# A change to a kernel

A Trainium2 kernel in Tile for eight cores. Each change is traced through the code before it is run; then its result is given, and at the end why.

## The reference

~~~python
import numpy as np
import jax
import jax.numpy as jnp
def _softmax(x, axis=-1):
    return jax.nn.softmax(x, axis=axis)
def _gelu(x):
    return jax.nn.gelu(x, approximate=True)
def _silu(x):
    return jax.nn.silu(x)
def _sigmoid(x):
    return jax.nn.sigmoid(x)
def _layernorm(x, axis=-1, eps=1e-05):
    m = jnp.mean(x, axis=axis, keepdims=True)
    v = jnp.var(x, axis=axis, keepdims=True)
    return (x - m) / jnp.sqrt(v + eps)
def _scatter_add(tgt, idx, src, axis=0):
    return tgt.at[idx].add(src)
def _segment_sum(src, seg, n):
    return jax.ops.segment_sum(src, seg, n)
kernel_name = 'mk_adj_preln_d2_adj_r2_2010b6'
def setup_float32(seed: int=0):
    np.random.seed(seed)
    _w = jnp.asarray
    def _rec_inputs():
        import jax
        import jax.numpy as jnp
        _gk = jax.random.key(0)
        x = -0.000929 + 1 * jax.random.normal(jax.random.fold_in(_gk, 1), (8192, 64), jnp.float32)
        _a = jax.random.bernoulli(jax.random.fold_in(_gk, 2), 0.000244141, (8192, 8192))
        _a = jnp.logical_or(_a, jnp.swapaxes(_a, -1, -2))
        _a = jnp.logical_or(_a, jnp.eye(8192, dtype=bool))
        _af = _a.astype(jnp.float32)
        _af = _af * jax.random.uniform(jax.random.fold_in(_gk, 3), (8192, 8192), jnp.float32, 0.05, 1)
        adj = _af
        return (x, adj)
    x, adj = _rec_inputs()
    def _L0_gnn_setup():
        import jax, jax.numpy as jnp
        import numpy as np
        P_DROP = 0.1
        key = jax.random.key(0)
        k1, k2, k3 = jax.random.split(key, 3)
        N, D = (8192, 64)
        x = jax.random.normal(k1, (N, D), dtype=jnp.float32)
        adj = jax.random.uniform(k2, (N, N), dtype=jnp.float32)
        u = jax.random.uniform(k3, (N, D), dtype=jnp.float32)
        return {'x': x, 'adj': adj, 'u': u}
    _L0_gnn_all = _L0_gnn_setup()
    _L0_gnn_in = {k: v for k, v in _L0_gnn_all.items() if k in ('u',)}
    del _L0_gnn_all
    def _L1_gnn_setup():
        import jax, jax.numpy as jnp
        import numpy as np
        N = 8192
        F_IN = 64
        F_OUT = 64
        key = jax.random.key(0)
        k1, k2, k3 = jax.random.split(key, 3)
        inp = jax.random.normal(k1, (N, F_IN), dtype=jnp.float32)
        adj = jax.random.uniform(k2, (N, N), dtype=jnp.float32)
        limit = np.sqrt(6.0 / (F_IN + F_OUT)).astype(np.float32)
        W = jax.random.uniform(k3, (F_IN, F_OUT), dtype=jnp.float32, minval=-limit, maxval=limit)
        b = jnp.zeros((F_OUT,), dtype=jnp.float32)
        return {'input': inp, 'adj': adj, 'W': W, 'b': b}
    _L1_gnn_all = _L1_gnn_setup()
    _L1_gnn_in = {k: v for k, v in _L1_gnn_all.items() if k in ('W', 'b')}
    del _L1_gnn_all
    return {'x': x, 'adj': adj, 'L0_gnn_u': _L0_gnn_in['u'], 'L1_gnn_W': _L1_gnn_in['W'], 'L1_gnn_b': _L1_gnn_in['b']}
def reference_float32(x, adj, L0_gnn_u, L1_gnn_W, L1_gnn_b):
    import jax
    import jax.numpy as jnp
    def _L0_gnn_ref(x, adj, u):
        import jax, jax.numpy as jnp
        import numpy as np
        P_DROP = 0.1
        keep = (u >= P_DROP).astype(x.dtype)
        x_drop = x * keep / (1.0 - P_DROP)
        return jnp.matmul(adj, x_drop)
    def _L1_gnn_ref(input, adj, W, b):
        import jax, jax.numpy as jnp
        import numpy as np
        N = 8192
        F_IN = 64
        F_OUT = 64
        h = input @ W
        out = adj @ h + b
        return out
    h = jnp.maximum(_layernorm(x, axis=-1), 0.0)
    x = x + _L0_gnn_ref(h, adj, L0_gnn_u)
    h = jnp.maximum(_layernorm(x, axis=-1), 0.0)
    x = x + _L1_gnn_ref(h, adj, L1_gnn_W, L1_gnn_b)
    return x
_drawn_inputs = setup_float32
def setup_float32(seed=0):
    import zlib
    import numpy as np
    out = dict(_drawn_inputs(seed))
    spreads = {'L1_gnn_b': (0.0, 0.1)}
    factors = {}
    for name, (base, spread) in spreads.items():
        noise = np.random.default_rng([zlib.crc32(name.encode()), seed]).standard_normal(out[name].shape)
        drawn = base * np.exp(spread * noise) if base else spread * noise
        out[name] = jnp.asarray(drawn.astype(out[name].dtype))
    for name, factor in factors.items():
        out[name] = (out[name] * factor).astype(out[name].dtype)
    return out
def setup_inputs():
    return {k: jnp.asarray(v).astype(jnp.bfloat16) for k, v in setup_float32(0).items()}
def reference(**inputs):
    out = reference_float32(**{k: v.astype(jnp.float32) for k, v in inputs.items()})
    return jax.tree.map(lambda v: v.astype(jnp.bfloat16), out)
~~~

## The kernel

This version passes the check below.

~~~python
from concourse import mybir
F32 = mybir.dt.float32
BF16 = mybir.dt.bfloat16
ALU = mybir.AluOpType
AX = mybir.AxisListType
ACTF = mybir.ActivationFunctionType
ALL = [list(range(8))]
def input_shard_spec():
    return {}
LAST = ((0, 3), (3, 2), (5, 2), (7, 1))
def plan():
    MM, HALF, FLIP = 34, 3200, 602
    flips, t, free = {}, 2500, 8300
    for c in range(8):
        t += 2900 if c == 1 else 364 if c > 1 else 0
        for R0, n in ((0, 4), (4, 4)) if c < 7 else LAST:
            t += HALF * n // 4
            free = max(free + (900 if R0 == 0 and 0 < c < 7 else 0), t + 1000)
            for R in range(R0, R0 + n):
                free += FLIP
                flips[c, R] = free
    last = t
    cuts = lambda c: ((0, 4), (4, 2), (6, 1), (7, 1)) if c < 7 else ((0, 3), (3, 2), (5, 1), (6, 1), (7, 1))
    ready = {("l1", c, R0, n): max(13200, flips[c, R0 + n - 1] + 180) for c in range(8) for R0, n in cuts(c)}
    cost = lambda op: {"l1": op[-1] * 8 * MM, "l2": 4 * MM}.get(op[0], 120)
    rank = lambda op: (0,) if op[0] in ("turn", "project") else (1, op[1], op[2]) if op[0] == "l1" else (2, op[2], op[1], op[3]) if op[2] < 6 else (2, 6 + op[1] // 4, op[2], op[1])
    now, order = 0, []
    while ready:
        able = [op for op in ready if ready[op] <= now]
        if not able:
            now = min(ready.values())
            continue
        op = min(able, key=rank)
        del ready[op]
        order.append(op)
        now += cost(op)
        if op[0] == "l1" and op[2] + op[3] == 8:
            ready["turn", op[1]] = now + (900 if op[1] != 6 else 1250)
        elif op[0] == "turn":
            ready["project", op[1]] = now + 330
        elif op[0] == "project":
            j = op[1]
            sent = now + 700
            seen = sent + 1100 + (min(3600, last - sent) if sent < last else 0)
            for i in range(8):
                for h in range(2):
                    ready["l2", i, j, h] = max(seen, flips[i, 4 * h + 3] + 180)
    return order
def kernel(tc, ins, outs):
    import concourse.bass as bass
    from concourse.masks import make_identity
    nc = tc.nc
    x, adj, u = ins["x"], ins["adj"], ins["L0_gnn_u"]
    W, b = ins["L1_gnn_W"], ins["L1_gnn_b"]
    out = outs[0]
    D = 64
    with (
        tc.sbuf_pool(name="const", bufs=1) as const,
        tc.sbuf_pool(name="nat", bufs=3) as natp,
        tc.sbuf_pool(name="tail", bufs=1) as tailp,
        tc.sbuf_pool(name="work", bufs=2) as work,
        tc.sbuf_pool(name="once", bufs=1) as once,
        tc.psum_pool(name="pl", bufs=2) as pl,
        tc.psum_pool(name="pa", bufs=1) as pap,
    ):
        xs = const.tile([128, 8, D], BF16, name="xs")
        us = const.tile([128, 8, D], BF16, name="us")
        ws = const.tile([D, D], BF16, name="ws")
        bs = const.tile([128, D], BF16, name="bs")
        identb = const.tile([128, 128], BF16, name="identb")
        adjT = [const.tile([128, 8, 4, 256], BF16, name=f"adjT{c}") for c in range(8)]
        h1m = const.tile([128, 8 * D], BF16, name="h1m")
        h1a = const.tile([128, 8, 8 * D], BF16, name="h1a")
        g2m = [const.tile([128, D], BF16, name=f"g2m{c}") for c in range(8)]
        g2a = [const.tile([128, 8, D], BF16, name=f"g2a{c}") for c in range(8)]
        om = [const.tile([128, 2 * D], BF16, name=f"om{g}") for g in range(4)]
        oa = [const.tile([128, 8, 4 * D], BF16, name=f"oa{g}") for g in range(2)]
        x1 = const.tile([128, 8, D], F32, name="x1")
        mhalf = const.tile([128, 1], F32, name="mhalf")
        eps = const.tile([128, 1], F32, name="eps")
        acc2 = [pap.tile([128, 2, D], F32, name=f"acc2{g}") for g in range(4)]
        with tc.collective(
            replica_groups=ALL, shared_outs=[h1a[:]] + [g[:] for g in g2a] + [o[:] for o in oa], sems=11
        ) as cc:
            sems = list(cc.sems)
            def send(dst, src, k):
                cc.remote_dma_broadcast_einops(dst[:], src[:], remote_sem=sems[k], repeat="R p f -> S p R f")
            pid = nc.partition_id()
            nc.gpsimd.memset(eps[:], 1e-5)
            nc.gpsimd.memset(mhalf[:], -0.5)
            make_identity(nc, identb[:])
            def alloc(c, h):
                if c < 7:
                    return [(4 * h, 4, natp.tile([128, 4, 1024], BF16, name="nat"))]
                return [(R, n, tailp.tile([128, 4, 256 * n], BF16, name=f"tail{R}")) for R, n in (LAST[:2], LAST[2:])[h]]
            rows = adj[:, :].rearrange("(s R i c) (a j) -> c a R i s j", s=4, R=8, i=32, c=8, a=4)
            def load(c, tiles, order=(0, 2, 1, 3)):
                for R, n, nat in tiles:
                    for a in order:
                        lo = 256 * R
                        nc.sync.dma_start(out=nat[32 * a:32 * a + 32], in_=rows[c, a, bass.ds(pid, 1), :, :, lo:lo + 256 * n].rearrange("R i s j -> (R i) s j"))
            def flip(c, tiles):
                tf = adjT[c][:].rearrange("p R t i -> p (R t i)").bitcast(F32).rearrange("p (R t s i) -> p R t s i", R=8, t=4, s=4)
                for R0, n, nat in tiles:
                    natf = nat[:].bitcast(F32).rearrange("p s (R j t) -> p R t s j", R=n, t=4)
                    for R in range(n):
                        nc.vector.transpose(out=tf[:, R0 + R], in_=natf[:, R])
            def l1(c, acc, R0, n):
                for R in range(R0, R0 + n):
                    for cj in range(8):
                        t, r = cj // 2, cj % 2
                        lhsT = adjT[c][:, R, t, :].rearrange("p (i r) -> p r i", r=2)[:, r, :]
                        nc.tensor.matmul(acc[:], lhsT, h1a[:, R, cj * D:cj * D + D], start=False, stop=(R == 7 and cj == 7))
            started = [False] * 4
            def l2(i, j, h):
                t, r = j // 2, j % 2
                for R in range(4 * h, 4 * h + 4):
                    lhsT = adjT[i][:, R, t, :].rearrange("p (i r) -> p r i", r=2)[:, r, :]
                    nc.tensor.matmul(acc2[i // 2][:, i % 2, :], lhsT, g2a[j][:, R, :], start=not started[i // 2], stop=(j == 7 and R == 7), skip_group_check=True)
                    started[i // 2] = True
            def h1():
                st = work.tile([128, 8, 6], F32, name="st8")
                mv = work.tile([128, 8, 2], F32, name="mv8")
                rs = work.tile([128, 8], F32, name="rs8")
                xc = once.tile([128, 8, D], F32, name="xc")
                keep = once.tile([128, 8, D], BF16, name="keep")
                nc.gpsimd.tensor_scalar(out=keep[:], in0=us[:], scalar1=0.1, scalar2=None, op0=ALU.is_ge)
                for c in range(8):
                    nc.vector.bn_stats(out=st[:, c, :], in_=xs[:, c, :])
                for c in range(8):
                    nc.vector.bn_aggr(out=mv[:, c, :], in_=st[:, c, :])
                nc.scalar.activation(rs[:], mv[:, :, 1], ACTF.Sqrt, bias=eps[:])
                nc.vector.tensor_tensor(out=xc[:], in0=xs[:], in1=mv[:, :, 0:1].to_broadcast([128, 8, D]), op=ALU.subtract)
                nc.vector.scalar_tensor_tensor(out=xc[:], in0=xc[:], scalar=0.0, in1=keep[:], op0=ALU.max, op1=ALU.mult)
                nc.vector.tensor_scalar_mul(rs[:], rs[:], 0.9)
                nc.vector.reciprocal(rs[:], rs[:])
                nc.vector.tensor_tensor(out=h1m[:].rearrange("p (c d) -> p c d", d=D), in0=xc[:], in1=rs[:].unsqueeze(2).to_broadcast([128, 8, D]), op=ALU.mult)
                return h1m
            def send_h1():
                send(h1a, h1m, 0)
                cc.wait_inc(sems[0], 16, acquire=[h1a[:]])
            def ln(c, acc):
                hc = work.tile([128, D], BF16, name="hc")
                rs = work.tile([128, 1], F32, name="rs")
                if c == 6:
                    sm = work.tile([128, 1], F32, name="sm")
                    sq = work.tile([128, D], F32, name="sq")
                    v = work.tile([128, 1], F32, name="v")
                    nc.scalar.activation(x1[:, c, :], acc[:], ACTF.Copy, accum_out=sm[:])
                    nc.gpsimd.tensor_scalar(out=sm[:], in0=sm[:], scalar1=-1.0 / D, scalar2=None, op0=ALU.mult)
                    nc.scalar.activation(hc[:], acc[:], ACTF.Relu, bias=sm[:])
                    nc.scalar.activation(sq[:], acc[:], ACTF.Square, bias=sm[:], accum_out=v[:])
                    nc.gpsimd.tensor_scalar(out=v[:], in0=v[:], scalar1=1.0 / D, scalar2=1e-5, op0=ALU.mult, op1=ALU.add)
                    nc.gpsimd.tensor_tensor(out=rs[:], in0=v[:], in1=mhalf[:], op=ALU.pow)
                    return hc, rs
                nm = work.tile([128, 1], F32, name="nm")
                sc = work.tile([128, D], F32, name="sc")
                st = work.tile([128, 6], F32, name="st")
                mv = work.tile([128, 2], F32, name="mv")
                nc.vector.tensor_scalar(out=sc[:], in0=acc[:], scalar1=-1.0 / D, scalar2=None, op0=ALU.mult, op1=ALU.add, accum_out=nm[:])
                nc.vector.tensor_scalar(out=hc[:], in0=acc[:], scalar1=nm[:], scalar2=0.0, op0=ALU.add, op1=ALU.max)
                nc.vector.bn_stats(out=st[:], in_=acc[:])
                nc.vector.bn_aggr(out=mv[:], in_=st[:])
                nc.vector.tensor_scalar(out=rs[:], in0=mv[:, 1:2], scalar1=1e-5, scalar2=None, op0=ALU.add)
                nc.vector.reciprocal(rs[:], rs[:])
                return hc, rs
            def turn(hc):
                pT = pap.tile([D, 128], BF16, name="pT")
                nc.tensor.transpose(pT[:], hc[:], identb[:])
                hT = work.tile([D, 128], BF16, name="hT")
                nc.scalar.copy(hT[:], pT[:])
                return hT
            def rest(c, acc, rs):
                if c != 6:
                    nc.scalar.activation(rs[:], rs[:], ACTF.Sqrt)
            def project(c, acc, hT, rs):
                pg = pap.tile([128, D], F32, name="pg")
                nc.tensor.matmul(pg[:], hT[:], ws[:], start=True, stop=True)
                nc.scalar.mul(g2m[c][:], pg[:], rs[:])
                send(g2a[c], g2m[c], 1 + c)
                cc.wait_inc(sems[1 + c], 16, acquire=[g2a[c][:]])
                if c != 6:
                    nc.scalar.copy(x1[:, c, :], acc[:])
                nc.gpsimd.tensor_tensor(out=x1[:, c, :], in0=x1[:, c, :], in1=bs[:], op=ALU.add)
            E = mybir.EngineType
            with tc.manual_schedule(engines={E.PE, E.DVE, E.Activation, E.Pool, E.SP}):
                halves = [(c, h) for c in range(8) for h in range(2)]
                nats = {}
                def take():
                    if halves:
                        c, h = halves.pop(0)
                        nats[c, h] = alloc(c, h)
                        return c, nats[c, h]
                def fetch():
                    if (p := take()):
                        load(*p)
                first = take()
                load(*first, order=(0,))
                rows8 = lambda t, p: t[:, :].rearrange("(s R i c) d -> R s i (c d)", s=4, R=8, c=8)[bass.ds(p, 1)].rearrange("R s i f -> (R s) i f")
                nc.sync.dma_start(out=xs[:].rearrange("p c d -> p (c d)"), in_=rows8(x, pid))
                nc.scalar.dma_start(out=us[:].rearrange("p c d -> p (c d)"), in_=rows8(u, pid))
                load(*first, order=(2, 1, 3))
                fetch()
                h1()
                gate = take()
                nc.vector.memset(gate[1][0][2][:, 0, 0:2], 0.0)
                send_h1()
                load(*gate)
                nc.scalar.dma_start(out=ws[:], in_=W[:, :])
                nc.scalar.dma_start(out=bs[:], in_=b[None, :].to_broadcast([128, D]))
                accs, hcs, hTs = {}, {}, {}
                flipped = {}
                for op in plan():
                    kind, c = op[0], op[1]
                    if kind == "l1":
                        R0, n = op[2:]
                        if R0 == 0:
                            accs[c] = pl.tile([128, D], F32, name="acc")
                            nc.tensor.matmul(accs[c][:], identb[:], xs[:, c, :], start=True, stop=False)
                        while flipped.get(c, 0) < R0 + n:
                            h = 0 if c not in flipped else 1
                            flip(c, nats[c, h])
                            flipped[c] = sum(nats[c, h][-1][:2])
                            fetch()
                        l1(c, accs[c], R0, n)
                        if R0 + n == 8:
                            hcs[c] = ln(c, accs[c])
                    elif kind == "turn":
                        hTs[c] = turn(hcs[c][0])
                        rest(c, accs[c], hcs[c][1])
                    elif kind == "project":
                        project(c, accs[c], hTs[c], hcs[c][1])
                    else:
                        l2(*op[1:])
                        if op[2] == 7 and op[3] == 1 and c % 2 == 1:
                            g = c // 2
                            nc.vector.tensor_tensor(out=om[g][:].rearrange("p (c d) -> p c d", d=D), in0=acc2[g][:], in1=x1[:, c - 1:c + 1, :], op=ALU.add)
                            slot = oa[g // 2][:, :, 2 * D * (g % 2):2 * D * (g % 2) + 2 * D]
                            send(slot, om[g], 9 + g // 2)
                            if g % 2 == 1:
                                cc.wait_inc(sems[9 + g // 2], 32, acquire=[oa[g // 2][:]])
                ov = out[:, :].rearrange("(s R i g c) d -> g s i R (c d)", s=4, R=8, g=2, c=4)
                with tc.If(pid == 0):
                    for g in range(2):
                        for a in range(4):
                            (nc.sync if a % 2 == 0 else nc.scalar).dma_start(out=ov[g, a], in_=oa[g][32 * a:32 * a + 32])
~~~

## The check

Each version is built for the chip and then run in the instruction-level simulator with its race detector on. The run must end, and the outputs must be finite and agree with the reference within bounds. A version can fail by a data race, a semaphore race, a deadlock, NaN or inf, wrong values, a read of memory that it has not written, or a refusal by the build. The simulator fills memory that was never written with NaN and refuses most reads of bytes that still belong to an earlier tile. Tile gives a tile its slot at its first write; tiles of one tag take their slots in the order in which the code first writes them, while other ready work may be reordered; a deadlock over slots is found when the kernel is built. The race detector takes semaphore waits and drains, with what follows from them, as order. Queue order serves between TensorE's matmuls and transposes, except in the row-tile case below; on another engine it does not order a compute instruction's write after an earlier compute instruction's read, whatever the distance. It also counts as data races, when nothing orders them, two engines on one PSUM bank and 32-partition quadrant, reads included; two matmuls from different row tiles of one tiling mode into one bank and quadrant; and two Pool instructions in which different Q7 cores both read or both write the same 16 partitions, the cores being counted from each operand's start partition. A wait on an engine's compute instruction covers its earlier compute instructions. Most reads of SBUF or PSUM bytes last written under another tensor's name are refused, padding included.

## Change 1, to the kernel above

~~~diff
--- before.py
+++ after.py
@@ -9,19 +9,19 @@
     return {}
 LAST = ((0, 3), (3, 2), (5, 2), (7, 1))
 def plan():
-    MM, HALF, FLIP = 34, 3200, 602
-    flips, t, free = {}, 2500, 8300
+    MM, HALF, FLIP = 36, 3200, 602
+    flips, t, free = {}, 2700, 9300
     for c in range(8):
         t += 2900 if c == 1 else 364 if c > 1 else 0
         for R0, n in ((0, 4), (4, 4)) if c < 7 else LAST:
             t += HALF * n // 4
-            free = max(free + (900 if R0 == 0 and 0 < c < 7 else 0), t + 1000)
+            free = max(free + (1450 if R0 == 0 and 0 < c < 7 else 0), t + 1100)
             for R in range(R0, R0 + n):
                 free += FLIP
                 flips[c, R] = free
     last = t
     cuts = lambda c: ((0, 4), (4, 2), (6, 1), (7, 1)) if c < 7 else ((0, 3), (3, 2), (5, 1), (6, 1), (7, 1))
-    ready = {("l1", c, R0, n): max(13200, flips[c, R0 + n - 1] + 180) for c in range(8) for R0, n in cuts(c)}
+    ready = {("l1", c, R0, n): max(13500, flips[c, R0 + n - 1] + 180) for c in range(8) for R0, n in cuts(c)}
     cost = lambda op: {"l1": op[-1] * 8 * MM, "l2": 4 * MM}.get(op[0], 120)
     rank = lambda op: (0,) if op[0] in ("turn", "project") else (1, op[1], op[2]) if op[0] == "l1" else (2, op[2], op[1], op[3]) if op[2] < 6 else (2, 6 + op[1] // 4, op[2], op[1])
     now, order = 0, []
@@ -99,12 +99,16 @@
                     for a in order:
                         lo = 256 * R
                         nc.sync.dma_start(out=nat[32 * a:32 * a + 32], in_=rows[c, a, bass.ds(pid, 1), :, :, lo:lo + 256 * n].rearrange("R i s j -> (R i) s j"))
+            after = []
             def flip(c, tiles):
                 tf = adjT[c][:].rearrange("p R t i -> p (R t i)").bitcast(F32).rearrange("p (R t s i) -> p R t s i", R=8, t=4, s=4)
                 for R0, n, nat in tiles:
                     natf = nat[:].bitcast(F32).rearrange("p s (R j t) -> p R t s j", R=n, t=4)
                     for R in range(n):
                         nc.vector.transpose(out=tf[:, R0 + R], in_=natf[:, R])
+                        while after:
+                            rs = after.pop()
+                            nc.vector.reciprocal(rs[:], rs[:])
             def l1(c, acc, R0, n):
                 for R in range(R0, R0 + n):
                     for cj in range(8):
@@ -153,26 +157,33 @@
                     nc.gpsimd.tensor_scalar(out=v[:], in0=v[:], scalar1=1.0 / D, scalar2=1e-5, op0=ALU.mult, op1=ALU.add)
                     nc.gpsimd.tensor_tensor(out=rs[:], in0=v[:], in1=mhalf[:], op=ALU.pow)
                     return hc, rs
-                nm = work.tile([128, 1], F32, name="nm")
-                sc = work.tile([128, D], F32, name="sc")
                 st = work.tile([128, 6], F32, name="st")
                 mv = work.tile([128, 2], F32, name="mv")
-                nc.vector.tensor_scalar(out=sc[:], in0=acc[:], scalar1=-1.0 / D, scalar2=None, op0=ALU.mult, op1=ALU.add, accum_out=nm[:])
-                nc.vector.tensor_scalar(out=hc[:], in0=acc[:], scalar1=nm[:], scalar2=0.0, op0=ALU.add, op1=ALU.max)
+                if c == 7:
+                    nm = work.tile([128, 1], F32, name="nm")
+                    sc = work.tile([128, D], F32, name="sc")
+                    nc.vector.tensor_scalar(out=sc[:], in0=acc[:], scalar1=-1.0 / D, scalar2=None, op0=ALU.mult, op1=ALU.add, accum_out=nm[:])
+                    nc.vector.tensor_scalar(out=hc[:], in0=acc[:], scalar1=nm[:], scalar2=0.0, op0=ALU.add, op1=ALU.max)
                 nc.vector.bn_stats(out=st[:], in_=acc[:])
                 nc.vector.bn_aggr(out=mv[:], in_=st[:])
-                nc.vector.tensor_scalar(out=rs[:], in0=mv[:, 1:2], scalar1=1e-5, scalar2=None, op0=ALU.add)
-                nc.vector.reciprocal(rs[:], rs[:])
-                return hc, rs
+                if c < 7:
+                    nc.vector.tensor_scalar(out=hc[:], in0=acc[:], scalar1=mv[:, 0:1], scalar2=0.0, op0=ALU.subtract, op1=ALU.max)
+                    nc.scalar.activation(rs[:], mv[:, 1:2], ACTF.Sqrt, bias=eps[:])
+                    after.append(rs)
+                    return hc, rs
+                return hc, (rs, mv)
             def turn(hc):
                 pT = pap.tile([D, 128], BF16, name="pT")
                 nc.tensor.transpose(pT[:], hc[:], identb[:])
                 hT = work.tile([D, 128], BF16, name="hT")
                 nc.scalar.copy(hT[:], pT[:])
                 return hT
-            def rest(c, acc, rs):
-                if c != 6:
-                    nc.scalar.activation(rs[:], rs[:], ACTF.Sqrt)
+            def finish(c, rs):
+                if c == 7:
+                    rs, mv = rs
+                    nc.scalar.activation(rs[:], mv[:, 1:2], ACTF.Sqrt, bias=eps[:])
+                    nc.vector.reciprocal(rs[:], rs[:])
+                return rs
             def project(c, acc, hT, rs):
                 pg = pap.tile([128, D], F32, name="pg")
                 nc.tensor.matmul(pg[:], hT[:], ws[:], start=True, stop=True)
@@ -227,7 +238,7 @@
                             hcs[c] = ln(c, accs[c])
                     elif kind == "turn":
                         hTs[c] = turn(hcs[c][0])
-                        rest(c, accs[c], hcs[c][1])
+                        hcs[c] = hcs[c][0], finish(c, hcs[c][1])
                     elif kind == "project":
                         project(c, accs[c], hTs[c], hcs[c][1])
                     else:
~~~

### Trace

1. Hunks in order.
 - `plan()`: MM 34→36, start values 2700/9300, gap 900→1450, 1000→1100, gate 13200→13500. These alter only the order of `l1`, `turn`, `project` and `l2` ops.
 - `flip`: a new Python list `after`. After a transpose, pending `rs` tiles get `nc.vector.reciprocal`.
 - `ln`: `nm` and `sc` only for c == 7. For c < 6, `hc` comes from `mv[:, 0:1]`, ScalarE writes `rs` as Sqrt(var + eps), and `rs` joins `after`. c == 7 returns `(rs, mv)`.
 - `rest` becomes `finish`: Sqrt and reciprocal for c == 7 only.
 - Main loop: `hcs[c]` is rebuilt with `finish`'s result.

2. The `plan()` times, run by hand.
 - c=0 first half: t = 2700+3200 = 5900, free = max(9300, 7000) = 9300, flips 9902, 10504, 11106, 11708.
 - c=0 second half: t = 9100, flips 12310, 12912, 13514, 14116.
 - c=1: t = 9100+2900+3200 = 15200, free = max(14116+1450, 16300) = 16300, flips 16902 to 18708. Second half: t = 18400, free = 19500, flips 20102 to 21908.
 - c=2: t = 21964, free = max(23358, 23064) = 23358, last of the first half 25766. Second half from 26264 to 28672.
 - c=3: t = 28728, free = 30122, last of the first half 32530.

3. The order that follows. `l1(0,0,4)` is ready at 13500 and costs 4·8·36 = 1152, so it ends at 14652. `(4,2)` ends at 15228, `(6,1)` at 15516, `(7,1)` at 15804. Then `ready["turn", 0]` = 15804+900 = 16704. The only other entries are `l1` ops of c ≥ 1, the earliest being `l1(1,0,4)` at 18708+180 = 18888. So `turn 0` runs at 16704, `now` becomes 16824, and `project 0` is ready at 17154, still before 18888. The emitted order is l1(0,7,1), turn 0, project 0, l1(1,0,4).

4. Does the reciprocal of `rs` for c=0 come before its reader? `ln(0)` emits `nc.scalar.activation(rs[:], mv[:, 1:2], ACTF.Sqrt, bias=eps[:])` and `after.append(rs)`. The only place that empties `after` is `flip`. `flip` is called only under `kind == "l1"`, in `while flipped.get(c, 0) < R0 + n`. For c=0 both calls happened earlier: `flip(0)` with h=0 at `(0,4)`, and h=1 at `(4,2)`, where `flipped[0]` becomes 8. The ops `(6,1)` and `(7,1)` call none, and `ln(0)` follows `(7,1)`. The next flip is at `l1(1,0,4)`, after `project 0`.

5. Does `finish` supply it instead? `if c == 7:` guards both of its instructions; for c=0 it returns `rs` unchanged. `project(0)` then emits `nc.scalar.mul(g2m[c][:], pg[:], rs[:])` while the last traced write of `rs` is the Sqrt. The framework builds dependencies from traced order: the mul depends on the Sqrt, and the later reciprocal becomes a write after the mul's read. Thus g2m[0] = pg·σ, where pg/σ is needed. No scheduling freedom can turn this round, since the later write must wait for the read.

6. A middle trip. For c=1, `(7,1)` is ready at 21908+180 = 22088 and ends at 22376, turn is ready at 23276, project at about 23726. `l1(2,0,4)` is ready at 25946. The `l2` ops for j=0 (seen = 17274+700+1100+3600 = 22674) fill the gap but call no flip. For c=2, `(7,1)` ends near 29140, project comes near 30490, and `l1(3,0,4)` at 32710. The spacing stays the same: c=5 ends near 49432, project near 50782, and `l1(6,0,4)` is ready at 52822+180 = 53002. So all of c=0..5 are scaled by σ.

7. Size of the error. The factor against the right value is σ² = var + eps of an x1 row. x has variance about 1. The layer adds weighted neighbours (each row has about four besides the diagonal, weights 0.05 to 1), plus a self term correlated with x, so the variance lies clearly above 1, near 2, and varies by row. Six of the eight node groups j feed `l2` with such g2a. Their share of the output is of order one, so the error is far beyond bf16 rounding. All values stay finite: σ is moderate and eps is positive.

8. c=6 and c=7. For c=6, `rs` is var^-0.5 from Pool `pow`, and `finish` passes it through: correct. c=7 unpacks `rs, mv`, then Sqrt and reciprocal are traced before `project 7`: correct. `mv` for c=7 has no later tile of its tag, so it is still live there.

9. Could a deadlock come first? The DVE reciprocal for c=0 sits behind the first transpose of `flip(1, 0)` and waits for ScalarE's mul, which waits for PE's `pg` matmul. Both are queued before `l1(1,0,4)` and need nothing from that flip. The chain closes without a cycle. The `rs` tag has two slots, and each tile's last use (for c=0..5 the reciprocal at the next flip) precedes the next `ln`; c=5's entry is popped at flip(6, 0).

10. New operands. `scalar1=mv[:, 0:1]` is an fp32 [128,1] pointer scalar in SBUF, while `acc` is the one PSUM tensor input; both start at partition 0. `op0=subtract` gives acc − mean, then max 0, as intended. `bn_aggr` writes `mv` before it and before the Sqrt. `eps` is memset by Pool at the start. The removed `nm`/`sc` have no other reader for c < 7. ScalarE reads `mv` from SBUF, which adds no PSUM bank sharing.

11. Does the new order harm the `l2` finish? `project 7` comes near 62908 and its data is seen near 64828, while j=6 is seen near 60084 and at most 16 ops of 144 follow. Each `om[g]` is then emitted after its pair's last `l2`, with `(i, 7, 0)` inserted before `(i, 7, 1)`. PSUM tags are unchanged at 2+4+1+1 = 8 banks.

12. Weighing. The certain fault is the late reciprocal: `project` for c=0..5 is traced before the flip that would invert `rs`. It breaks no ordering rule, since every access is tracked, so the run should end with finite but wrong outputs. The forecast is wrong values.

Verdict before the run: it gives wrong values (chance of passing: 4 in 100).

### Result

The version gave wrong values.

~~~text
AssertionError: relative error 7.150837e-01 > 2e-2
assert 0.7150836645659944 < 0.02
~~~

## Trying a fix

Steps 4 to 6 of the trace found this fault. The relative error 7.150837e-01 against 2e-2 fits `g2m` of c = 0 to 5 multiplied by `rs` before `nc.vector.reciprocal(rs[:], rs[:])`. The repair has to trace that reciprocal before each `project`; `finish` is the last helper called ahead of it.

~~~diff
--- before.py
+++ after.py
@@ -180,4 +180,7 @@
                 return hT
             def finish(c, rs):
+                while after:
+                    late = after.pop()
+                    nc.vector.reciprocal(late[:], late[:])
                 if c == 7:
                     rs, mv = rs
~~~

Each pending `rs` of c below 6 is now inverted at its `turn`, before `project` is traced, so the `mul` depends on the reciprocal. A flip that came earlier would still take it, and the shared list prevents a second inversion; c = 7 finds it empty. No tile, semaphore or bank is added, and the reciprocal waits only for the Sqrt. The remaining risk is a fault in the new order of `plan()` that wrong values hid, which looks small. Chance of passing: 91 in 100.

The patched version passed the check.

The pass confirms that taking the reciprocal before `project` cures the fault, in the simulator and not on a chip. The patch gives up the deferral behind a transpose: under this plan no flip falls between `ln(c)` and `finish` for c = 0 to 5, so the loop in `flip` always finds `after` empty. Inverting in `ln` after the Sqrt would serve as well. The early Sqrt and the shorter `ln` remain.

## Why change 1 failed

Tile takes dependencies from the traced order, so a read gets the last write traced before it, and a later in-place update waits for that read. The earlier kernel was protected because `ln` took the reciprocal itself and `rest` applied the Sqrt before `project`. A chip running the failing version would compute the same wrong values.

The trace in hindsight. The forecast of wrong values was right. Steps 4 and 5 decided it, and both hold. Recounting the plan gives the same 16704 and 18888 for c = 0, and 17154 for its `project`. The later project times, given as "near", leave out the waits behind `l2` ops already running: a full count puts `project 5` at 50992, still before 53002, and `project 7` at 63180 with its data seen at 65100, where the trace has 50782, 62908 and 64828. Step 11's bound of 16 `l2` ops after that is too low: the full count leaves 20, the 16 of j = 7 and four of j = 6. The order that the argument needs is unchanged. Step 7's variance "near 2" was an estimate; the result shows a large error but not that variance. The failing run reached the comparison, so no deadlock came first, as step 9 argued. The pass of the patched version bears out the cause, steps 8 and 10 and the conclusion of step 11, as far as the simulator's check reaches: the rest of the change brought no second fault.

To carry over. When a change moves an instruction into a deferred list, run the op order by hand and check that the list is emptied, in traced order, between the producer and the first reader of every trip. Tile keeps conflicting accesses to a tile in traced order, so a late in-place update silently leaves the reader with the old value.
